# A change to a kernel

A Trainium2 kernel in raw Bass. Each change is traced through the code before it is run; then its result is given, and at the end why.

## The inputs

From the reference program:

~~~python
kernel_name = 'mk_sandwich_d1_jaxref_r2_9a5a61'
~~~

The reference program's inputs, by name, type and shape:

~~~text
L0_attn_x: float32 [2, 4096, 512]
L0_attn_w_qkv: float32 [1536, 512]
L0_attn_w_proj: float32 [512, 512]
L0_attn_b_proj: float32 [512]
L0_ffn_Wq: float32 [512, 512]
L0_ffn_Wk: float32 [512, 512]
L0_ffn_Wv: float32 [512, 512]
L0_ffn_Wqa: float32 [512, 64]
L0_ffn_Wqb: float32 [64, 512]
L0_ffn_Wka: float32 [512, 64]
L0_ffn_Wkb: float32 [64, 512]
L0_ffn_Wg1a: float32 [512, 16]
L0_ffn_Wg1b: float32 [16, 512]
L0_ffn_bg1: float32 [512]
L0_ffn_Wg2a: float32 [512, 16]
L0_ffn_Wg2b: float32 [16, 512]
L0_ffn_bg2: float32 [512]
L0_ffn_We: float32 [512, 4]
L0_ffn_Wga: float32 [512, 64]
L0_ffn_Wgb: float32 [64, 512]
L0_ffn_norm_w: float32 [64]
L0_ffn_Wo: float32 [512, 512]
~~~

## The kernel

This version passes the check below. Parts that the changes do not touch are left out, as marked.

~~~python
import concourse.bass as bass
from concourse import mybir
from contextlib import ExitStack
BATCH, SEQ, C = 2, 4096, 512
P = 128
KT = C // P
TILES = SEQ // P
GT = 4
GROUPS = TILES // GT
H1, D1 = 16, 32
H2, D2 = 8, 64
PAIRS = H2 // 2
NEXP = 4
REGION = 13316
PATHS = 1 + NEXP
LORA, GLR = 64, 16
ROW_G, ROW_ONE = LORA, LORA + 2 * GLR
HALF = P // 2
NORMALIZER = 16.0
EPS = 1e-5
EPS_Z = 1.1920928955078125e-07
W_SCALE = 64.0
QZ_SCALE = 64.0
TINY = 1e-30
LS_SCALE = 16.0
S_SCALE = 8.0
REGION2 = 13056
ACT_SET_LN_EXP = 6
CONSTS = {}
_at = 0
for _name, _n in (("ident", P), ("causal", P), ("centred", P), ("halves", 2), ("blocks", P),
                  ("score", NEXP), ("one_rows", 1),
                  ("take_low", 1), ("take_high", 1)):
    CONSTS[_name] = (_at, _at + _n)
    _at += _n
N_CONSTS = _at
L_COLS = 2 * P + NEXP
def sandwich_kernel(nc, x_d, wqkv_d, wproj_d, bproj_d, wb_d, wl_d, ws_d, wo_d, nw_d, consts_d, out_d):
    f32, f16 = mybir.dt.float32, mybir.dt.float16
    ALU = mybir.AluOpType
    ACT = mybir.ActivationFunctionType
    X = mybir.AxisListType.X
    q_d = nc.dram_tensor("q_cols", [BATCH * TILES, P, KT * P], f32, kind="Internal").ap()
# ... lines 44 to 48 left out
    with ExitStack() as ctx:
        def sb(name, *shape, dt=f32):
            return ctx.enter_context(nc.sbuf_tensor(name, [P, *shape], dt))
# ... lines 52 to 62 left out
        def const(name):
            a, b = CONSTS[name]
            return cst[:, a:b]
        ident, causal, centred, halves = const("ident"), const("causal"), const("centred"), const("halves")
        blocks, score, one_rows = const("blocks"), const("score"), const("one_rows")
# ... lines 68 to 73 left out
        cursor = [0, 0]
        def cut(*shape, own=0, dt=f32):
            n = 1
            for k in shape:
                n *= k
            words = n // 2 if dt == f16 else n
            a = (region, region2)[own][:, cursor[own]:cursor[own] + words]
            cursor[own] += words
            if dt == f16:
                a = a.bitcast(f16)
            if len(shape) == 1:
                return a
            names = "abcd"[:len(shape)]
            return a.rearrange(f"p ({' '.join(names)}) -> p {' '.join(names)}", **dict(zip(names, shape)))
        xn8 = cut(2 * GT, 2 * C, dt=f16)
        xT4 = cut(2, 2, KT, GT * P, dt=f16)
        q4 = cut(GT, KT, P)
        xf = cut(C)
        k16 = cut(2, C, dt=f16)
        assert cursor[0] <= REGION, cursor
        cursor[0] = 0
        moment = cut(KT, C)
        ctxT = cut(KT, P)
        cursor[0] = 2 * GT * C
        w_in = cut(KT, 2 * C)
        cursor[0] = 2 * GT * C
        mix_f = cut(KT, C)
        cursor[0] = 0
        qz, xn = cut(C), cut(2, C, dt=f16)
        xnT, qz16 = cut(2, KT, P, dt=f16), cut(2, KT, P, dt=f16)
        logit_s, lowf = cut(4), cut(2, P)
        low = cut(4, P, dt=f16)
        gch = cut(3 * C)
        logsig = cut(3, C)
        ls16 = gch[:, 0:2 * C].bitcast(f16).rearrange("p (x a b) -> p x a b", x=2, a=2)
        v, vm = cut(2, C), cut(NEXP, C)
        ep1, em1, ep2, em2 = cut(C), cut(C), cut(C), cut(C)
        q1g, k1g, q2g, k2g = ep1, em1, ep2, em2
        kd = cut(C)
        q1T, k1T, q2T, k2T = cut(PAIRS, P), cut(PAIRS, P), cut(PAIRS, P), cut(PAIRS, P)
        assert cursor[0] <= REGION, cursor
        qm = cut(NEXP, PAIRS, P, own=1)
        am1, am2 = cut(2, PAIRS, P, own=1), cut(2, PAIRS, P, own=1)
        state = cut(PAIRS, PATHS, P, own=1)
        carry = cut(PAIRS, PATHS, D2, own=1)
        sil, x1 = cut(2, C, own=1), cut(2, C, own=1)
# ... lines 120 to 155 left out
        psum = ctx.enter_context(nc.psum_tensor("psum", [P, 8, 512], f32))
        bank = [psum[:, i, :] for i in range(8)]
        bank16 = [x.bitcast(f16) for x in bank]
        sems = {}
        def S(name):
            if name not in sems:
                sems[name] = ctx.enter_context(nc.semaphore(name))
            return sems[name]
        CREDITS = {
# ... lines 165 to 179 left out
        def cur(n):
            return n + 2
        def prev(n):
            return n + 1
        def loads(n, p):
            return (n - p) * 8 + 16
        def wait_alone(eng, sem, value):
            eng.wait_ge(sem, value)
            eng.nop(nofuse=True)
        def whole(ap):
            return ap.rearrange("p a b -> p (a b)")
        def batches(eng):
            return eng.Fori(0, BATCH)
# ... lines 193 to 195 left out
            def load_tile(u, slot):
                sp.dma_start(x4[:, slot, :], x_t[bass.ds(u, 1), :, :].rearrange("a p c -> (a p) c")).then_inc(S(f"x4{slot}_in"), 16)
            def load(j, p):
                sp.dma_start(xb[:, p, :], x_p[bass.ds(j, 1), p, :, :].rearrange("a p c -> (a p) c")).then_inc(S(f"xb{p}_in"), 16)
                sp.dma_start(qb[:, p, :, :].rearrange("p a b -> p (a b)"),
                             q_p[bass.ds(j, 1), p, :, :].rearrange("a p c -> (a p) c")).then_inc(S(f"qb{p}_in"), 16)
            def store(j, p):
                wait_alone(sp, S("out_ok"), cur(j * 2 + p))
                sp.dma_start(out_p[bass.ds(j, 1), p, :, :].rearrange("a p c -> (a p) c"), ob[:, p, :]).then_inc(S(f"out{p}"), 16)
# ... lines 205 to 237 left out
        def _(pe):
# ... lines 239 to 242 left out
            def mm3(out, lhs, rhs, start, stop):
                mm(out, lhs(0), rhs(0), start=start, stop=False)
                mm(out, lhs(0), rhs(1), start=False, stop=False)
                return mm(out, lhs(1), rhs(0), start=False, stop=stop)
            def den(n, p, ahead=True):
                pe.wait_ge(S(f"qb{p}_in"), loads(n, p))
                if ahead:
                    pe.wait_ge(S("carry_ok"), n)
                for g in range(KT):
                    last = mm(bank[3][:, g * P:(g + 1) * P], kden[:, g, :], qb[:, p, g, :], start=True, stop=True)
                last.then_inc(S("den_pe"), 1)
            def y_mm(n):
                pe.wait_ge(S("qz_ok"), cur(n))
                mm(bank[3], ones16[0:HALF, :], bias16[0:HALF, :], start=True, stop=False)
                for g in range(KT):
                    last = mm3(bank[3], lambda x: qz16[:, x, g, :], lambda x: mix[:, x, g, :], False, g == KT - 1)
                last.then_inc(S("y_pe"), 1)
            def xn_transpose(n, again=True):
                pe.wait_ge(S("xn_ok"), cur(n))
                if again:
                    pe.wait_ge(S("out_ok"), n)
                for g in range(KT):
                    for part in range(2):
                        at = (part * KT + g) * P
                        last = nc.tensor.transpose(bank16[7][:, at:at + P], xn[:, part, g * P:(g + 1) * P], ident16[:, :])
                last.then_inc(S("t_pe"), 1)
# ... lines 269 to 278 left out
            def label_bc(n):
                pe.wait_ge(S("labi_ok"), cur(n))
                pe.wait_ge(S("am1_ok"), prev(n))
                mm(bank[0][:, 0:P], ones16[:, :], lab_i[:, :], start=True, stop=True).then_inc(S("rx_pe"), 1)
            def second(out, which, k):
                if which == 1:
                    return mm(out, low[:, 1, :], ws[:, 0, k, :], start=True, stop=True)
                h = slice(0, LORA) if which < 3 else slice(LORA, P)
                mm(out, low[:, which, :], ws[:, 0, k, :], start=True, stop=False)
                return mm(out, low[h, which, :], ws[h, 1, k, :], start=False, stop=True)
            def gates(n):
                pe.wait_ge(S("low_ok"), cur(n))
                pe.wait_ge(S("low0_ok"), cur(n))
                pe.wait_ge(S("am1_ok"), prev(n))
                pe.wait_ge(S("am2_ok"), prev(n))
                for k, which in ((0, 1), (1, 1), (2, 0)):
                    last = second(bank[4 + k], which, k)
                last.then_inc(S("g_pe"), 1)
            def wide(n, where, w0, done):
                for g in range(KT):
                    last = mm3(bank[where], lambda x: xnT[:, x, g, :], lambda x: wb[:, x, g, w0:w0 + C], g == 0, g == KT - 1)
                last.then_inc(S(done), 1)
            def project_v(n):
                pe.wait_ge(S("carry1_ok"), prev(n))
                wide(n, 1, 2 * C, "v_pe")
            def project_k2(n):
                pe.wait_ge(S("v_ok"), cur(n))
                second(bank[1], 3, 4).then_inc(S("k2_pe"), 1)
            def project_k(n):
                pe.wait_ge(S("mb_ok"), cur(n))
                for g in range(KT):
                    mm3(bank[0], lambda x: xnT[:, x, g, :], lambda x: wb[:, x, g, C:2 * C], g == 0, g == KT - 1)
            def project_q(n):
                pe.wait_ge(S("ls_ok"), cur(n))
                second(bank[4], 2, 3)
                wide(n, 5, 0, "q1_pe")
            def cumulate(n):
                pe.wait_ge(S("lsl_ok"), cur(n))
                pe.wait_ge(S("same_ok"), cur(n))
                pe.wait_ge(S("hm_ok"), cur(n))
                pe.wait_ge(S("kd_ok"), cur(n))
                pe.wait_ge(S("carry_ok"), prev(n))
                for gate, weights, done in ((0, centred16[:, :], "cum1_pe"), (1, same_d[:, :], "cum_pe")):
                    mm(bank[1 + gate], weights, ls16[:, 0, gate, :], start=True, stop=False)
                    mm(bank[1 + gate], weights, ls16[:, 1, gate, :], start=False, stop=True).then_inc(S(done), 1)
            def half_sums(n):
                pe.wait_ge(S("e1_ok"), cur(n))
                for pr in range(PAIRS):
                    f = slice(pr * P, (pr + 1) * P)
                    for x in range(2):
                        mm(bank[1][:, pr * 10:pr * 10 + 2], ls16[:, x, 0, f], halves16[:, :], start=(x == 0), stop=(x == 1))
                    for x in range(2):
                        last = mm(bank[1][:, pr * 10 + 2:pr * 10 + 10], ls16[:, x, 1, f],
                                  hm[:, :, :].rearrange("p e h -> p (e h)"), start=(x == 0), stop=(x == 1))
                last.then_inc(S("sum_pe"), 1)
            def transposes(n):
                pe.wait_ge(S("sil_ok"), cur(n))
                for src, where, ready in ((q1g, 5, "q1g_ok"), (k1g, 0, "k1g_ok"), (q2g, 4, "q2g_ok"), (k2g, 6, "k2g_ok")):
                    pe.wait_ge(S(ready), cur(n))
                    for g in range(PAIRS):
                        last = nc.tensor.transpose(bank[where][:, g * P:(g + 1) * P], src[:, g * P:(g + 1) * P], ident)
                    last.then_inc(S("tr_pe"), 1)
# ... lines 341 to 363 left out
            def inter(n):
                pe.wait_ge(S("out_ok"), prev(n))
                pe.wait_ge(S("state_ok"), cur(n))
                pe.wait_ge(S("qm_ok"), cur(n))
                for pr in range(PAIRS):
                    for path in range(PATHS):
                        q = q1T[:, pr, :] if path == 0 else qm[:, path - 1, pr, :]
                        last = mm(bank[7][:, pr * P:(pr + 1) * P], q, state[:, pr, path, :],
                                  start=(pr == 0 and path == 0), stop=False, skip_group_check=True)
                last.then_inc(S("inter_pe"), 1)
            def intra(n, p):
                pe.wait_ge(S("am_ok"), cur(n))
                for pr in range(PAIRS):
                    for odd in range(2):
                        h = 2 * pr + odd
                        last = mm(bank[7][:, h * D2:(h + 1) * D2], am1[:, odd, pr, :], v[:, p, h * D2:(h + 1) * D2],
                                  start=False, stop=True, skip_group_check=True)
                last.then_inc(S("o_pe"), 1)
            def og_transpose(n):
                pe.wait_ge(S("og_ok"), cur(n))
                for g in range(KT):
                    for part in range(2):
                        at = (part * KT + g) * P
                        last = nc.tensor.transpose(bank16[7][:, at:at + P], og16[:, part, g * P:(g + 1) * P], ident16[:, :])
                last.then_inc(S("og_pe"), 1)
            def out_mm(n):
                pe.wait_ge(S("ogT_ok"), cur(n))
                for g in range(KT):
                    last = mm3(bank[7], lambda x: ogT[:, x, g, :], lambda x: wo[:, x, g, :], g == 0, g == KT - 1)
                last.then_inc(S("wo_pe"), 1)
            def step(n, p, front=True, back=True, ahead=True):
                m, mp = n - 1, 1 - p
                if front:
                    low_rank(n)
                    project_v(n)
                    gates(n)
                    project_k2(n)
                    label_bc(n)
                if back:
                    inter(m)
                    intra(m, mp)
                if ahead:
                    den(n + 1, mp)
                if front:
                    project_k(n)
                    project_q(n)
                if back:
                    og_transpose(m)
                if front:
                    cumulate(n)
                if back:
                    out_mm(m)
                if front:
                    half_sums(n)
                if ahead:
                    y_mm(n + 1)
                if front:
                    transposes(n)
                    state_products(n, p, ahead)
                    scores(n, 0)
                if ahead:
# ... lines 425 to 438 left out
                def keys(g, p, t):
                    u = g * GT + t
                    pe.wait_ge(S("xT4_full"), cur(u))
                    pe.wait_ge(S("kl_ok"), prev(u))
                    for k in range(KT):
                        last = mm3(bank[2], lambda x: xT4[:, p, x, k, t * P:(t + 1) * P], lambda x: wqk[:, x, k, C:2 * C],
                                   k == 0, k == KT - 1)
                    last.then_inc(S("k_pe"), 1)
                def queries(g, p, m):
                    if m == 0:
                        pe.wait_ge(S("xT4_full"), g * GT + GT + 1)
                    pe.wait_ge(S("q_read"), g * KT + m + 1)
                    for k in range(KT):
                        last = mm3(bank[3], lambda x: wqk[:, x, k, m * P:(m + 1) * P], lambda x: xT4[:, p, x, k, :],
                                   k == 0, k == KT - 1)
                    last.then_inc(S("q_pe"), 1)
                def moments(g, p, t, first, final):
                    pe.wait_ge(S("kl_ok"), cur(g * GT + t))
                    for j in range(KT):
                        for x, y_, begins, ends in ((0, 0, True, False), (0, 1, False, False), (1, 0, False, True)):
                            last = mm(bank[4 + j], xn8[:, p * GT + t, x * C + j * P:x * C + (j + 1) * P], k16[:, y_, :],
                                      start=first and begins, stop=final and ends, skip_group_check=True)
                    last.then_inc(S("moment_pe"), 1)
                def group(g, p, first=False, ahead=True):
                    for t in range(GT):
                        keys(g, p, t)
                        if ahead:
                            transpose4(g + 1, 1 - p, t)
                        queries(g, p, t)
                        moments(g, p, t, first and t == 0, not ahead and t == GT - 1)
# ... lines 469 to 505 left out
        def _(act):
# ... lines 507 to 511 left out
            for k in range(KT):
                act.wait_ge(S(f"wqk{k}_in"), 16)
                ac(wqk[:, 0, k, :], w_in[:, k, :], ACT.Copy, scale=W_SCALE).then_inc(S("wqk_high"), 1)
            act.wait_ge(S("setup"), 1)
            def rstd_of(n, k, src, eps):
                ac(junk[:, :], src, ACT.Square, accum_out=ss[:, k, :]).then_inc(S(f"ss{k}_ok"), 1)
                act.wait_ge(S(f"ss{k}_ok"), n + 1)
                ac(lnv[:, k, :], ss[:, k, :], ACT.Ln, bias=eps[:, :], scale=1.0 / C).then_inc(S(f"lnv{k}_ok"), 1)
                act.wait_ge(S(f"lnv{k}_ok"), n + 1)
                ac(rstd[:, k, :], lnv[:, k, :], ACT.Exp, scale=-0.5).then_inc(S(f"rstd{k}"), 1)
            def to_cols(n, dst, where, k, done):
                act.wait_ge(S("tr_pe"), n * 4 + 2 + k)
                ac(dst.rearrange("p a b -> p (a b)"), bank[where], ACT.Copy).then_inc(S(done), 1)
            def ahead_centre(n, p):
                act.wait_ge(S(f"xb{p}_in"), loads(n, p))
                ac(junk[:, :], xb[:, p, :], ACT.Copy, scale=1.0 / C, accum_out=xmean[:, :]).then_inc(S("xmean_ok"), 1)
                act.wait_ge(S("xmean_ok"), n + 1)
                ac(xb[:, p, :], xb[:, p, :], ACT.Identity, bias=xmean[:, :], scale=-1.0).then_inc(S("xc_ok"), 1)
            def ahead_norm1(n):
                act.wait_ge(S("y_pe"), cur(n))
                rstd_of(n, 0, bank[3], eps_y)
            def ahead_norm2(n, p):
                act.wait_ge(S("x1_ok"), cur(n))
                rstd_of(n, 1, x1[:, p, :], zero_eps)
                act.wait_ge(S("rstd1"), n + 1)
                act.wait_ge(S("t_pe"), prev(n))
                ac(xn[:, 0], x1[:, p, :], ACT.Copy, scale=rstd[:, 1, :]).then_inc(S("xnh_ok"), 1)
            def ahead_full(n, p):
                act.wait_ge(S("t_pe"), cur(n))
                act.wait_ge(S("q1_pe"), prev(n))
                ac(xnT.rearrange("p x a b -> p (x a b)"), bank16[7], ACT.Copy).then_inc(S("xnT_ok"), 1)
                ac(x1[:, p, :], x1[:, p, :], ACT.Identity, bias=xmean[:, :]).then_inc(S("x1m_ok"), 1)
            def ahead_z(n):
                act.wait_ge(S("den_pe"), cur(n))
                ac(bank[3], bank[3], ACT.Ln, bias=eps_z[:, :]).then_inc(S("zln_ok"), 1)
                act.wait_ge(S("zln_ok"), n + 1)
                ac(bank[3], bank[3], ACT.Exp, scale=-1.0).then_inc(S("z_ok"), 1)
            def front_low(n):
                act.wait_ge(S("low_pe"), cur(n))
                act.wait_ge(S("low_ok"), prev(n))
                ac(lowf[:, 0, :], bank[7][:, 0:P], ACT.Identity, bias=one_rows, scale=1.0 / (W_SCALE * S_SCALE))
                ac(lowf[:, 1, :], bank[7][:, P:2 * P], ACT.Copy, scale=1.0 / (W_SCALE * S_SCALE)).then_inc(S("low1_ok"), 1)
                ac(logit_s, bank[7][:, 2 * P:2 * P + NEXP], ACT.Copy, scale=1.0 / W_SCALE).then_inc(S("low0_ok"), 1)
            def front_router(n):
                act.wait_ge(S("ldiff_ok"), n + 1)
                ac(lexp[:, :], ldiff[:, :], ACT.Exp, accum_out=lsum[:, :]).then_inc(S("lexp_ok"), 1)
            def front_gates(n, part):
                if part == 1:
                    act.wait_ge(S("abs_ok"), cur(n))
                    ac(gch, gch, ACT.Exp, scale=-1.0).then_inc(S("ex_ok"), 1)
                    act.wait_ge(S("ex_ok"), cur(n))
                    ac(gch, gch, ACT.Ln, bias=1.0).then_inc(S("ln_ok"), 1)
                    return
                act.wait_ge(S("g_pe"), cur(n))
                act.wait_ge(S("ls_ok"), prev(n))
                ac(gch, psum[:, 4:7, :].rearrange("p a b -> p (a b)"), ACT.Abs).then_inc(S("abs_ok"), 1)
            def front_sig_high(n):
                act.wait_ge(S("ls_ok"), cur(n))
                ac(ls16[:, 0].rearrange("p a b -> p (a b)"), logsig[:, 0:2, :].rearrange("p a b -> p (a b)"), ACT.Copy,
                   scale=LS_SCALE).then_inc(S("lsh_ok"), 1)
            def front_sig(n):
                ac(logsig[:, 2, :], logsig[:, 2, :], ACT.Exp).then_inc(S("sig_ok"), 1)
            def front_v(n, p):
                act.wait_ge(S("v_pe"), cur(n))
                ac(v[:, p, :], bank[1], ACT.Copy, scale=1.0 / W_SCALE).then_inc(S("v_ok"), 1)
            def front_ke(n):
                act.wait_ge(S("kd_ok"), cur(n))
                ac(kd, kd, ACT.Exp).then_inc(S("ke_ok"), 1)
            def front_exps(n):
                act.wait_ge(S("cum1_pe"), cur(n))
                act.wait_ge(S("tr_pe"), n * 4 + 1)
                act.wait_ge(S("u_pe"), prev(n))
                ac(ep1, bank[1], ACT.Exp, scale=1.0 / LS_SCALE)
                ac(em1, bank[1], ACT.Exp, scale=-1.0 / LS_SCALE).then_inc(S("e1_ok"), 1)
                act.wait_ge(S("cum_pe"), cur(n))
                ac(ep2, bank[2], ACT.Exp, scale=1.0 / LS_SCALE)
                ac(em2, bank[2], ACT.Exp, scale=-1.0 / LS_SCALE).then_inc(S("e2_ok"), 1)
            def front_exs(n, p):
                act.wait_ge(S("sum_pe"), cur(n))
                act.wait_ge(S("state_ok"), prev(n))
                ac(exs[:, p, :, :, :].rearrange("p a b c -> p (a b c)"), bank[1][:, 0:PAIRS * 10], ACT.Exp,
                   scale=1.0 / LS_SCALE).then_inc(S("exs_ok"), 1)
            def front_transposed(n):
                act.wait_ge(S("inter_pe"), prev(n))
                act.wait_ge(S("a_pe"), n * 2 + 1)
                to_cols(n, q1T, 5, 0, "q1T_ok")
                to_cols(n, k1T, 0, 1, "k1T_ok")
            def front_transposed2(n):
                act.wait_ge(S("qm_ok"), prev(n))
                to_cols(n, q2T, 4, 2, "q2T_ok")
                to_cols(n, k2T, 6, 3, "k2T_ok")
            def back_square(n):
                act.wait_ge(S("o_pe"), cur(n))
                act.wait_ge(S("og_ok"), prev(n))
                ac(osq[:, :], bank[7], ACT.Square).then_inc(S("osq_ok"), 1)
            def back_rms(n):
                act.wait_ge(S("oms_ok"), n + 2)
                ac(oln[:, :], oms[:, :], ACT.Ln, bias=zero_eps[:, :], scale=1.0 / D2).then_inc(S("oln_ok"), 1)
                act.wait_ge(S("oln_ok"), n + 1)
                ac(ors[:, :], oln[:, :], ACT.Exp, scale=-0.5).then_inc(S("ors_ok"), 1)
            def back_og(n):
                act.wait_ge(S("og_pe"), cur(n))
                act.wait_ge(S("wo_pe"), prev(n))
                ac(ogT[:, :, :, :].rearrange("p x a b -> p (x a b)"), bank16[7], ACT.Copy).then_inc(S("ogT_ok"), 1)
            def back_norm3(n):
                act.wait_ge(S("wo_pe"), cur(n))
                rstd_of(n, 2, bank[7], eps_scaled)
            def step(n, p, front=True, back=True, ahead=True):
                m = n - 1
                if front:
                    front_low(n)
                    front_v(n, p)
                    front_gates(n, 0)
                    front_router(n)
                    front_gates(n, 1)
                    front_ke(n)
                if ahead:
                    ahead_z(n + 1)
                if back:
                    back_square(m)
                if front:
                    front_sig_high(n)
                if back:
                    back_rms(m)
                if front:
                    front_sig(n)
                if back:
                    back_og(m)
                if front:
                    front_exps(n)
                if back:
                    back_norm3(m)
                if front:
                    front_exs(n, p)
                if ahead:
                    ahead_centre(n + 1, 1 - p)
                    ahead_norm1(n + 1)
                if front:
                    front_transposed(n)
                if ahead:
                    ahead_norm2(n + 1, 1 - p)
                if front:
# ... lines 654 to 656 left out
            with batches(act) as b:
                def norm_tile(u):
                    act.wait_ge(S("xmv_ok"), u + 1)
                    ac(lnv1[:, :], mv1[:, 1:2], ACT.Ln, bias=zero_eps[:, :]).then_inc(S("xlnv_ok"), 1)
                    act.wait_ge(S("xlnv_ok"), u + 1)
                    ac(rstd1[:, :], lnv1[:, :], ACT.Exp, scale=-0.5).then_inc(S("xrstd_ok"), 1)
                def full4(g, p, t):
                    act.wait_ge(S("xT4_pe"), cur(g * GT + t))
                    ac(xT4[:, p, :, :, t * P:(t + 1) * P].rearrange("p x k c -> p (x k) c"),
                       bank16[t % 2].rearrange("p (k c) -> p k c", k=2 * KT), ACT.Copy).then_inc(S("xT4_full"), 1)
                def key_high(u):
                    act.wait_ge(S("k_pe"), cur(u))
                    act.wait_ge(S("moment_pe"), prev(u))
                    act.wait_ge(S("kacc_ok"), prev(u))
                    ac(k16[:, 0, :], bank[2], ACT.Relu).then_inc(S("kh_ok"), 1)
                def query(g, m):
                    if m == 0:
                        act.wait_ge(S("q4_out"), g * (16 * GT) + 1)
                    act.wait_ge(S("q_pe"), g * KT + m + 2)
                    ac(q4[:, :, m, :], bank[3].rearrange("p (t c) -> p t c", t=GT), ACT.Relu,
                       scale=1.0 / W_SCALE).then_inc(S("q_read"), 1)
                def high(u, slot, moments_before=None):
                    act.wait_ge(S("xf_ok"), cur(u))
                    if moments_before is not None:
                        act.wait_ge(S("moment_pe"), prev(moments_before))
                    ac(xn8[:, slot, 0:C], xf, ACT.Copy).then_inc(S("xh_ok"), 1)
                def store_q(g):
                    wait_alone(act, S("q_read"), g * KT + KT + 1)
                    for t in range(GT):
                        act.dma_start(q_g[bass.ds(g, 1), t, :, :].rearrange("a p c -> (a p) c"),
                                      q4[:, t, :, :].rearrange("p a b -> p (a b)")).then_inc(S("q4_out"), 16)
# ... lines 688 to 739 left out
        def _(pool):
# ... lines 741 to 748 left out
            def then_step(instruction):
                instruction.then_inc(S("late_steps"), 1)
                prepared[0] += 1
                pool.wait_ge(S("late_steps"), prepared[0])
            def late(src, dst, scale, by, lo, hi):
                flat_to = dst.rearrange("p x a b -> p x (a b)")
                then_step(nc.gpsimd.tensor_scalar(src[:, lo:hi], src[:, lo:hi], by, scale, ALU.mult, ALU.mult))
                then_step(nc.gpsimd.tensor_scalar(flat_to[:, 0, lo:hi], src[:, lo:hi], 1.0, 1.0, ALU.mult, ALU.mult))
                then_step(nc.gpsimd.tensor_tensor(flat_to[:, 1, lo:hi], src[:, lo:hi], flat_to[:, 0, lo:hi], ALU.subtract))
            def row_sums(w, rows):
                half = C // 2
                tree = fold[:, 0:rows, :]
                then_step(nc.gpsimd.tensor_tensor(tree, w[:, :, 0:half], w[:, :, half:C], ALU.add))
                while half > 1:
                    half //= 2
                    then_step(nc.gpsimd.tensor_tensor(tree[:, :, 0:half], tree[:, :, 0:half], tree[:, :, half:2 * half], ALU.add))
                then_step(nc.gpsimd.tensor_scalar(wsum[:, 0:rows], tree[:, :, 0], 1.0 / C, 1.0, ALU.mult, ALU.mult))
            def centre_rows(w, rows):
                for g in range(rows):
                    then_step(nc.gpsimd.tensor_scalar(w[:, g, :], w[:, g, :], wsum[:, g:g + 1], 1.0, ALU.subtract, ALU.mult))
            def late_bias():
                row_sums(bproj[:, :].unsqueeze(1), 1)
                then_step(nc.gpsimd.tensor_scalar(bproj[:, :], bproj[:, :], wsum[:, 0:1], 2 * W_SCALE, ALU.subtract, ALU.mult))
                then_step(nc.gpsimd.tensor_scalar(bias16[:, :], bproj[:, :], 1.0, 1.0, ALU.mult, ALU.mult))
                low = slice(HALF // 2, HALF)
                then_step(nc.gpsimd.tensor_tensor(bias16[low, :], bproj[low, :], bias16[low, :], ALU.subtract))
# ... lines 775 to 791 left out
            def late_gates():
                gate_rows = ws_in[:, 0:2 * C]
                nc.gpsimd.tensor_scalar(gate_rows, whole(ws[:, 1, 0:2, :]), const("take_low"), 1.0, ALU.mult, ALU.mult)
                then_step(nc.gpsimd.tensor_scalar(whole(ws[:, 0, 0:2, :]), whole(ws[:, 0, 0:2, :]), const("take_high"), 1.0,
                                                  ALU.mult, ALU.mult))
                nc.gpsimd.tensor_tensor(whole(ws[:, 0, 0:2, :]), whole(ws[:, 0, 0:2, :]), gate_rows, ALU.add).then_inc(S("late_split"), 1)
                pool.wait_ge(S("late_split"), 1)
            def centre_projection(b, n):
                if n == 0:
                    wait_alone(pool, S("wproj_in"), b * 16 + 16)
                    row_sums(wproj, KT)
                else:
                    centre_rows(wproj, KT)
                    pool.sem_inc(S("wproj_ok"), 1)
            def load_context_weights():
                pool.dma_start(wv, wqkv_d[:, :, 2 * C:3 * C]).then_inc(S("wv_in"), 16)
                pool.dma_start(wproj, wproj_d).then_inc(S("wproj_in"), 16)
            def add_keys(u):
                pool.wait_ge(S("kl_ok"), cur(u))
                pool.wait_ge(S("kacc_ok"), prev(u))
                nc.gpsimd.tensor_tensor(kacc, kacc, k16, ALU.add).then_inc(S("kacc_ok"), 1)
            def back_qm(n):
                pool.wait_ge(S("q2T_ok"), cur(n))
                pool.wait_ge(S("mb_ok"), cur(n))
                pool.wait_ge(S("state_ok"), cur(n))
                pool.wait_ge(S("inter_pe"), prev(n))
                for e in range(NEXP):
                    last = nc.gpsimd.tensor_tensor(qm[:, e, :, :], q2T, mb[:, e, :].unsqueeze(1).to_broadcast([P, PAIRS, P]), ALU.mult)
                last.then_inc(S("qm_ok"), 1)
            def back_am(n):
                pool.wait_ge(S("am2_ok"), cur(n))
                pool.wait_ge(S("am1_ok"), cur(n))
                nc.gpsimd.tensor_tensor(am1[:, :, :, :], am1[:, :, :, :], am2[:, :, :, :], ALU.add).then_inc(S("am_ok"), 1)
            def front_vm(n, p):
                pool.wait_ge(S("v_ok"), cur(n))
                pool.wait_ge(S("hm_ok"), cur(n))
                wait_alone(pool, S("u_pe"), prev(n))
                for e in range(NEXP):
                    last = nc.gpsimd.tensor_scalar(vm[:, e, :], v[:, p, :], m4[:, e:e + 1], 1.0, ALU.mult, ALU.mult)
                last.then_inc(S("vm_ok"), 1)
            def front_k2(n):
                pool.wait_ge(S("kfac_ok"), n + 1)
                nc.gpsimd.tensor_tensor(kd.rearrange("p (h d) -> p h d", h=H2), kd.rearrange("p (h d) -> p h d", h=H2),
                                        kfac[:, :].unsqueeze(2).to_broadcast([P, H2, D2]), ALU.mult).then_inc(S("kr_ok"), 1)
                pool.wait_ge(S("e2_ok"), cur(n))
                pool.wait_ge(S("kr_ok"), cur(n))
                nc.gpsimd.tensor_tensor(k2g, kd, em2, ALU.mult).then_inc(S("k2g_ok"), 1)
            def front_state(n):
# ... lines 840 to 843 left out
                for odd, done in ((0, "state_half"), (1, "state_ok")):
# ... lines 845 to 847 left out
                    nc.gpsimd.tensor_tensor(state[h, :, :, h], carry[h, :, :, :],
                                            decay[h, :, :].unsqueeze(3).to_broadcast([D2, PAIRS, PATHS, D2]),
                                            ALU.mult).then_inc(S(done), 1)
            def step(n, p, front=True, back=True):
                if back:
                    back_qm(n - 1)
                    back_am(n - 1)
                if front:
                    front_vm(n, p)
                    front_k2(n)
                    front_state(n)
# ... lines 859 to 883 left out
        def _(dve):
# ... lines 885 to 903 left out
            def flat(ap):
                return ap.rearrange("p a b -> p (a b)")
            def heads(ap):
                return ap.rearrange("p (h d) -> p h d", h=H2)
            def wide(ap, n):
                return ap.unsqueeze(2).to_broadcast([ap.shape[0], ap.shape[1], n])
            def split(n, dst, src, high, done):
                ve.tensor_copy(dst[:, 0], src).then_inc(S(high), 1)
                dve.wait_ge(S(high), n + 1)
                ve.tensor_tensor(dst[:, 1], src, dst[:, 0], ALU.subtract).then_inc(S(done), 1)
            def ahead_residual(n, p, again=True):
                if again:
                    dve.wait_ge(S("out_ok"), n)
                dve.wait_ge(S("rstd0"), n + 1)
                dve.wait_ge(S("xc_ok"), cur(n))
                ve.scalar_tensor_tensor(x1[:, p, :], bank[3], rstd[:, 0, :], xb[:, p, :], ALU.mult, ALU.subtract).then_inc(S("x1_ok"), 1)
            def ahead_low(n, p):
                dve.wait_ge(S("xnh_ok"), cur(n))
                ve.scalar_tensor_tensor(xn[:, 1], x1[:, p, :], rstd[:, 1, :], xn[:, 0], ALU.mult, ALU.subtract).then_inc(S("xn_ok"), 1)
            def back_masks(n):
                dve.wait_ge(S("a_pe"), n * 2 + 2)
                dve.wait_ge(S("o_pe"), prev(n))
                for odd in range(2):
                    last = ve.tensor_tensor(am1[:, odd, :, :], bank[(0, 5)[odd]].rearrange("p (a b) -> p a b", a=PAIRS),
                                            causal.unsqueeze(1).to_broadcast([P, PAIRS, P]), ALU.mult)
                last.then_inc(S("am1_ok"), 1)
            def back_masks2(n):
                dve.wait_ge(S("a_pe"), n * 2 + 3)
                dve.wait_ge(S("am_ok"), prev(n))
                for odd in range(2):
                    last = ve.tensor_tensor(am2[:, odd, :, :], bank[(4, 6)[odd]].rearrange("p (a b) -> p a b", a=PAIRS),
                                            same_c[:, :].unsqueeze(1).to_broadcast([P, PAIRS, P]), ALU.mult)
                last.then_inc(S("am2_ok"), 1)
            def back_carry1(n):
                dve.wait_ge(S("u_pe"), cur(n))
                dve.wait_ge(S("state_ok"), cur(n))
                for odd in range(2):
                    h = slice(odd * D2, odd * D2 + D2)
                    last = ve.tensor_tensor(carry[h, :, 0, :], bank[1][h, :].rearrange("p (a b) -> p a b", a=PAIRS)[:, :, h],
                                            state[h, :, 0, h], ALU.add)
                last.then_inc(S("carry1_ok"), 1)
            def back_carry(n):
                for odd in range(2):
                    h = slice(odd * D2, odd * D2 + D2)
                    last = ve.tensor_tensor(carry[h, :, 1:PATHS, :], psum[h, 2:4, :].rearrange("p a (r e d) -> p (a r) e d", r=2, e=NEXP),
                                            state[h, :, 1:PATHS, h], ALU.add)
                last.then_inc(S("carry_ok"), 1)
            def front_low(n):
                dve.wait_ge(S("low1_ok"), cur(n))
                dve.wait_ge(S("q1_pe"), prev(n))
                up, down = slice(0, LORA), slice(LORA, P)
                g, g_low, g_copy = slice(ROW_G, ROW_ONE), slice(0, 2 * GLR), slice(2 * GLR, 4 * GLR)
                ve.tensor_copy(low[up, 0:4:2, :], lowf[up, :, :])
                ve.tensor_copy(low[down, 1:4:2, :], lowf[down, :, :])
                ve.tensor_copy(low[g_copy, 1, :], lowf[g, 0, :]).then_inc(S("lowh_ok"), 1)
                dve.wait_ge(S("lowh_ok"), n + 1)
                ve.tensor_tensor(low[g_low, 1, :], lowf[g, 0, :], low[g, 1, :], ALU.subtract)
                ve.tensor_tensor(low[down, 0:4:2, :], lowf[up, :, :], low[up, 0:4:2, :], ALU.subtract)
                ve.tensor_tensor(low[up, 3, :], lowf[down, 1, :], low[down, 3, :], ALU.subtract).then_inc(S("low_ok"), 1)
            def front_router(n):
                dve.wait_ge(S("low0_ok"), cur(n))
                ve.reduce_max(lmax[:, :], logit_s, X).then_inc(S("lmax_ok"), 1)
                dve.wait_ge(S("lmax_ok"), n + 1)
                ve.tensor_scalar(ldiff[:, :], logit_s, lmax[:, :], None, ALU.subtract).then_inc(S("ldiff_ok"), 1)
                dve.wait_ge(S("ldiff_ok"), n + 1)
                ve.scalar_tensor_tensor(lscore[:, :], ldiff[:, :], 0.0, score, ALU.is_equal, ALU.mult).then_inc(S("lscore_ok"), 1)
                dve.wait_ge(S("lscore_ok"), n + 1)
                ve.reduce_max(lab[:, :], lscore[:, :], X).then_inc(S("lab_ok"), 1)
                dve.wait_ge(S("lab_ok"), n + 1)
                dve.wait_ge(S("rx_pe"), prev(n))
                ve.tensor_scalar(lab_i[:, :], ident, lab[:, :], None, ALU.mult).then_inc(S("labi_ok"), 1)
                dve.wait_ge(S("vm_ok"), prev(n))
                ve.tensor_scalar(m4[:, :], score, lab[:, :], None, ALU.is_equal).then_inc(S("m4_ok"), 1)
                dve.wait_ge(S("m4_ok"), n + 1)
                dve.wait_ge(S("sum_pe"), prev(n))
                ve.tensor_tensor(hm[:, :, :], wide(m4[:, :], 2), halves.unsqueeze(1).to_broadcast([P, NEXP, 2]), ALU.mult).then_inc(S("hm_ok"), 1)
            def front_prob(n):
                dve.wait_ge(S("lexp_ok"), cur(n))
                ve.reciprocal(rr[:, :], lsum[:, :]).then_inc(S("rr_ok"), 1)
                dve.wait_ge(S("rr_ok"), n + 1)
                ve.tensor_scalar(rq[:, :], rr[:, :], D2 ** -0.5, None, ALU.mult).then_inc(S("rq_ok"), 1)
            def front_masks(n):
                dve.wait_ge(S("rx_pe"), cur(n))
# ... lines 987 to 994 left out
            def front_logsig(n):
                dve.wait_ge(S("ln_ok"), cur(n))
                dve.wait_ge(S("sum_pe"), prev(n))
                dve.wait_ge(S("sil_ok"), prev(n))
                ve.scalar_tensor_tensor(flat(logsig), psum[:, 4:7, :].rearrange("p a b -> p (a b)"), 0.0, gch,
                                        ALU.min, ALU.subtract).then_inc(S("ls_ok"), 1)
            def front_sil(n, p):
                dve.wait_ge(S("sig_ok"), cur(n))
                ve.tensor_tensor(sil[:, p, :], bank[6], logsig[:, 2, :], ALU.mult).then_inc(S("sil_ok"), 1)
            def front_lslow(n):
                dve.wait_ge(S("lsh_ok"), n + 1)
                ve.scalar_tensor_tensor(flat(ls16[:, 1]), flat(logsig[:, 0:2, :]), LS_SCALE, flat(ls16[:, 0]),
                                        ALU.mult, ALU.subtract).then_inc(S("lsl_ok"), 1)
            def front_kmax(n):
                dve.wait_ge(S("k2_pe"), cur(n))
                ve.reduce_max(kmax[:, :], heads(bank[1]), X).then_inc(S("kmax_ok"), 1)
            def front_kdiff(n):
                dve.wait_ge(S("kmax_ok"), n + 1)
                dve.wait_ge(S("kr_ok"), prev(n))
                dve.wait_ge(S("k2g_ok"), prev(n))
                ve.tensor_tensor(heads(kd), heads(bank[1]), wide(kmax[:, :], D2), ALU.subtract).then_inc(S("kd_ok"), 1)
            def front_kfac(n):
                dve.wait_ge(S("ke_ok"), cur(n))
                ve.reduce_sum(ksum[:, :], heads(kd), X).then_inc(S("ksum_ok"), 1)
                dve.wait_ge(S("ksum_ok"), n + 1)
                ve.reciprocal(krec[:, :], ksum[:, :]).then_inc(S("krec_ok"), 1)
                dve.wait_ge(S("krec_ok"), n + 1)
                ve.tensor_scalar(kfac[:, :], krec[:, :], rr[:, :], None, ALU.mult).then_inc(S("kfac_ok"), 1)
            def front_gated_1(n):
                dve.wait_ge(S("e1_ok"), cur(n))
                dve.wait_ge(S("q1_pe"), cur(n))
                ve.scalar_tensor_tensor(q1g, bank[5], D2 ** -0.5 / W_SCALE, ep1, ALU.mult, ALU.mult).then_inc(S("q1g_ok"), 1)
                ve.scalar_tensor_tensor(k1g, bank[0], 1.0 / W_SCALE, em1, ALU.mult, ALU.mult).then_inc(S("k1g_ok"), 1)
            def front_gated_q2(n):
                dve.wait_ge(S("e2_ok"), cur(n))
                dve.wait_ge(S("rq_ok"), n + 1)
                ve.scalar_tensor_tensor(q2g, bank[4], rq[:, :], ep2, ALU.mult, ALU.mult).then_inc(S("q2g_ok"), 1)
            def front_decay(n, p):
                dve.wait_ge(S("exs_ok"), cur(n))
                dve.wait_ge(S("state_ok"), prev(n))
                ve.tensor_tensor(decay[:, :, :], exs[:, 1 - p, :, :, 1], exs[:, p, :, :, 0], ALU.mult).then_inc(S("decay_ok"), 1)
            def ahead_qz(n, p):
                dve.wait_ge(S("z_ok"), cur(n))
                for g in range(KT):
                    last = ve.scalar_tensor_tensor(qz[:, g * P:(g + 1) * P], qb[:, p, g, :], ksum_q[:, g:g + 1],
                                                   bank[3][:, g * P:(g + 1) * P], ALU.mult, ALU.mult)
                last.then_inc(S("qzf_ok"), 1)
            def ahead_qz_split(n):
                dve.wait_ge(S("qzf_ok"), n + 1)
                dve.wait_ge(S("y_pe"), prev(n))
                split(n, qz16.rearrange("p x a b -> p x (a b)"), qz[:, :], "qzh_ok", "qz_ok")
            def back_norm(n):
                dve.wait_ge(S("osq_ok"), cur(n))
                ve.reduce_sum(oms[:, :], heads(osq[:, :]), X).then_inc(S("oms_ok"), 1)
            def back_normed(n, p):
                dve.wait_ge(S("ors_ok"), n + 1)
                ve.tensor_tensor(heads(og[:, :]), heads(bank[7]), wide(ors[:, :], D2), ALU.mult).then_inc(S("on_ok"), 1)
            def back_gated(n, p):
                dve.wait_ge(S("on_ok"), cur(n))
                ve.tensor_tensor(og[:, :], og[:, :], sil[:, p, :], ALU.mult).then_inc(S("ogf_ok"), 1)
            def back_split(n):
                dve.wait_ge(S("ogf_ok"), n + 1)
                dve.wait_ge(S("og_pe"), prev(n))
                split(n, og16[:, :, :], og[:, :], "ogh_ok", "og_ok")
            def back_out(n, p):
                dve.wait_ge(S(f"out{p}"), (n - p) * 8 + 1)
                dve.wait_ge(S("rstd2"), n + 1)
                dve.wait_ge(S("x1m_ok"), cur(n))
                ve.scalar_tensor_tensor(ob[:, p, :], bank[7], rstd[:, 2, :], x1[:, p, :], ALU.mult, ALU.add).then_inc(S("out_ok"), 1)
            def step(n, p, front=True, back=True, ahead=True):
                m, mp = n - 1, 1 - p
                if back:
                    back_masks(m)
                    back_carry1(m)
                    back_masks2(m)
                if front:
                    front_low(n)
                    front_router(n)
                if back:
                    back_carry(m)
                if front:
                    front_masks(n)
                    front_kmax(n)
                    front_kdiff(n)
                    front_prob(n)
                    front_logsig(n)
                if ahead:
                    ahead_qz(n + 1, mp)
                if back:
                    back_norm(m)
                if front:
                    front_lslow(n)
                if back:
                    back_normed(m, mp)
                    back_gated(m, mp)
                    back_split(m)
                if front:
                    front_kfac(n)
                    front_sil(n, p)
                if ahead:
                    ahead_qz_split(n + 1)
                if front:
                    front_gated_1(n)
                    front_gated_q2(n)
                if back:
                    back_out(m, mp)
                if front:
                    front_decay(n, p)
                if ahead:
                    ahead_residual(n + 1, mp)
                    ahead_low(n + 1, mp)
            with batches(dve) as b:
                dve.wait_ge(S("out_ok"), b * TILES + 1)
                def tile_stats(g, t):
                    u = g * GT + t
                    dve.wait_ge(S(f"x4{t}_in"), g * 16 + 16)
                    ve.bn_stats(st1[:, :], x4[:, t, :]).then_inc(S("xst_ok"), 1)
                    wait_alone(dve, S("xst_ok"), u + 1)
                    ve.bn_aggr(mv1[:, :], st1[:, :]).then_inc(S("xmv_ok"), 1)
                def tile_normed(g, p, t):
                    u = g * GT + t
                    dve.wait_ge(S("xrstd_ok"), u + 1)
                    ve.tensor_scalar(xf, x4[:, t, :], mv1[:, 0:1], rstd1[:, :], ALU.subtract, ALU.mult).then_inc(S("xf_ok"), 1)
                    dve.wait_ge(S("xf_ok"), cur(u))
                    dve.wait_ge(S("xh_ok"), cur(u))
                    ve.tensor_tensor(xn8[:, p * GT + t, C:2 * C], xf, xn8[:, p * GT + t, 0:C], ALU.subtract).then_inc(S("xn8_ok"), 1)
                def key_low(u):
                    dve.wait_ge(S("kh_ok"), cur(u))
                    ve.scalar_tensor_tensor(k16[:, 1, :], bank[2], 0.0, k16[:, 0, :], ALU.max, ALU.subtract).then_inc(S("kl_ok"), 1)
                def group(g, p, ahead=True, more=True):
                    for t in range(GT):
# ... lines 1126 to 1148 left out
                dve.wait_ge(S("ctx_pe"), b * 2 + 1)
                ve.tensor_scalar(ksum_c[:, :], bank[1][:, 0:KT], 1.0 / W_SCALE, None, ALU.mult).then_inc(S("ctx_ok"), 1)
                dve.wait_ge(S("ctx_ok"), b * 6 + 1)
                ve.tensor_tensor(kden[:, :, :], blocks.unsqueeze(1).to_broadcast([P, KT, P]), wide(ksum_c[:, :], P),
                                 ALU.mult).then_inc(S("ctx_ok"), 1)
                ve.tensor_scalar(ksum_q[:, :], ksum_c[:, :], TINY, QZ_SCALE, ALU.max, ALU.mult).then_inc(S("ctx_ok"), 1)
                ve.tensor_scalar(rk[:, :], ksum_c[:, :], TINY, None, ALU.max).then_inc(S("ctx_ok"), 1)
                dve.wait_ge(S("ctx_ok"), b * 6 + 4)
                ve.reciprocal(rk[:, :], rk[:, :]).then_inc(S("ctx_ok"), 1)
# ... lines 1158 to 1164 left out
                dve.wait_ge(S("mix_f_ok"), b + 1)
                ve.tensor_scalar(flat(mix[:, 0]), flat(mix_f), W_SCALE, None, ALU.mult).then_inc(S("mix_ok"), 1)
                n0 = b * TILES
                dve.wait_ge(S("mix_ok"), b * 2 + 1)
                ve.scalar_tensor_tensor(flat(mix[:, 1]), flat(mix_f), W_SCALE, flat(mix[:, 0]), ALU.mult, ALU.subtract).then_inc(S("mix_ok"), 1)
                dve.wait_ge(S("mix_ok"), b * 2 + 2)
                ahead_qz(n0, 0)
# ... lines 1172 to 1180 left out
def layouts(i):
    import numpy as np
    def tiles(w):
        return np.ascontiguousarray(w.reshape(w.shape[0] // P, P, w.shape[1]).transpose(1, 0, 2))
    a = {k: np.asarray(v) for k, v in i.items()}
    low = np.zeros((C, L_COLS), np.float32)
# ... lines 1187 to 1193 left out
    for gate, (w, bias) in enumerate((("L0_ffn_Wg1b", "L0_ffn_bg1"), ("L0_ffn_Wg2b", "L0_ffn_bg2"))):
# ... lines 1195 to 1201 left out
    def put(name, value):
        lo, hi = CONSTS[name]
        cst[:value.shape[0], lo:hi] = value
# ... lines 1205 to 1214 left out
    return {
# ... lines 1216 to 1223 left out
        "nw": np.ascontiguousarray(np.tile(a["L0_ffn_norm_w"], 2)[:, None]),
        "consts": cst,
    }
def kernel(**inputs):
# ... lines 1228 to 1232 left out
    args = [nc.dram_tensor(f"{n}_in", a.shape, mybir.dt.from_np(a.dtype), kind="ExternalInput").ap() for n, a in arrays.items()]
    out = nc.dram_tensor("out_rows", (BATCH * SEQ, C), mybir.dt.float32, kind="ExternalOutput").ap()
# ... lines 1235 to 1238 left out
~~~

## The check

Each version is built for the chip and then run in the instruction-level simulator with its race detector on. The run must end, and the outputs must be finite and agree with the reference within bounds. A version can fail by a data race, a semaphore race, a deadlock, NaN or inf, wrong values, a read of memory that it has not written, or a refusal by the build. The simulator fills memory that was never written with NaN and refuses most reads of bytes that still belong to an earlier tile.

## Change 1, to the kernel above

~~~diff
--- before.py
+++ after.py
@@ -11,7 +11,7 @@
 H2, D2 = 8, 64
 PAIRS = H2 // 2
 NEXP = 4
-REGION = 13316
+REGION = 13060
 PATHS = 1 + NEXP
 LORA, GLR = 64, 16
 ROW_G, ROW_ONE = LORA, LORA + 2 * GLR
@@ -24,6 +24,7 @@
 TINY = 1e-30
 LS_SCALE = 16.0
 S_SCALE = 8.0
+LOW_SCALE = 1.0 / (W_SCALE * S_SCALE)
 REGION2 = 13056
 ACT_SET_LN_EXP = 6
 CONSTS = {}
@@ -101,7 +102,7 @@
         cursor[0] = 0
         qz, xn = cut(C), cut(2, C, dt=f16)
         xnT, qz16 = cut(2, KT, P, dt=f16), cut(2, KT, P, dt=f16)
-        logit_s, lowf = cut(4), cut(2, P)
+        logit_s = cut(4)
         low = cut(4, P, dt=f16)
         gch = cut(3 * C)
         logsig = cut(3, C)
@@ -308,9 +309,10 @@
                 pe.wait_ge(S("mb_ok"), cur(n))
                 for g in range(KT):
                     mm3(bank[0], lambda x: xnT[:, x, g, :], lambda x: wb[:, x, g, C:2 * C], g == 0, g == KT - 1)
-            def project_q(n):
+            def project_q2(n):
                 pe.wait_ge(S("ls_ok"), cur(n))
                 second(bank[4], 2, 3)
+            def project_q1(n):
                 wide(n, 5, 0, "q1_pe")
             def cumulate(n):
                 pe.wait_ge(S("lsl_ok"), cur(n))
@@ -402,11 +404,13 @@
                 if back:
                     inter(m)
                     intra(m, mp)
+                if front:
+                    project_k(n)
+                    project_q2(n)
                 if ahead:
                     den(n + 1, mp)
                 if front:
-                    project_k(n)
-                    project_q(n)
+                    project_q1(n)
                 if back:
                     og_transpose(m)
                 if front:
@@ -548,10 +552,13 @@
                 ac(bank[3], bank[3], ACT.Exp, scale=-1.0).then_inc(S("z_ok"), 1)
             def front_low(n):
                 act.wait_ge(S("low_pe"), cur(n))
-                act.wait_ge(S("low_ok"), prev(n))
-                ac(lowf[:, 0, :], bank[7][:, 0:P], ACT.Identity, bias=one_rows, scale=1.0 / (W_SCALE * S_SCALE))
-                ac(lowf[:, 1, :], bank[7][:, P:2 * P], ACT.Copy, scale=1.0 / (W_SCALE * S_SCALE)).then_inc(S("low1_ok"), 1)
+                act.wait_ge(S("q1_pe"), prev(n))
+                up, down = slice(0, LORA), slice(LORA, P)
+                parts = bank[7][:, 0:2 * P].rearrange("p (x c) -> p x c", x=2)
                 ac(logit_s, bank[7][:, 2 * P:2 * P + NEXP], ACT.Copy, scale=1.0 / W_SCALE).then_inc(S("low0_ok"), 1)
+                ac(low[up, 0:4:2, :], parts[up], ACT.Copy, scale=LOW_SCALE)
+                ac(low[down, 1, :], parts[down, 0, :], ACT.Identity, bias=one_rows[down, :], scale=LOW_SCALE)
+                ac(low[down, 3, :], parts[down, 1, :], ACT.Copy, scale=LOW_SCALE).then_inc(S("low1_ok"), 1)
             def front_router(n):
                 act.wait_ge(S("ldiff_ok"), n + 1)
                 ac(lexp[:, :], ldiff[:, :], ACT.Exp, accum_out=lsum[:, :]).then_inc(S("lexp_ok"), 1)
@@ -625,8 +632,6 @@
                     front_router(n)
                     front_gates(n, 1)
                     front_ke(n)
-                if ahead:
-                    ahead_z(n + 1)
                 if back:
                     back_square(m)
                 if front:
@@ -635,6 +640,8 @@
                     back_rms(m)
                 if front:
                     front_sig(n)
+                if ahead:
+                    ahead_z(n + 1)
                 if back:
                     back_og(m)
                 if front:
@@ -950,16 +957,14 @@
                 last.then_inc(S("carry_ok"), 1)
             def front_low(n):
                 dve.wait_ge(S("low1_ok"), cur(n))
-                dve.wait_ge(S("q1_pe"), prev(n))
                 up, down = slice(0, LORA), slice(LORA, P)
                 g, g_low, g_copy = slice(ROW_G, ROW_ONE), slice(0, 2 * GLR), slice(2 * GLR, 4 * GLR)
-                ve.tensor_copy(low[up, 0:4:2, :], lowf[up, :, :])
-                ve.tensor_copy(low[down, 1:4:2, :], lowf[down, :, :])
-                ve.tensor_copy(low[g_copy, 1, :], lowf[g, 0, :]).then_inc(S("lowh_ok"), 1)
-                dve.wait_ge(S("lowh_ok"), n + 1)
-                ve.tensor_tensor(low[g_low, 1, :], lowf[g, 0, :], low[g, 1, :], ALU.subtract)
-                ve.tensor_tensor(low[down, 0:4:2, :], lowf[up, :, :], low[up, 0:4:2, :], ALU.subtract)
-                ve.tensor_tensor(low[up, 3, :], lowf[down, 1, :], low[down, 3, :], ALU.subtract).then_inc(S("low_ok"), 1)
+                parts = bank[7][:, 0:2 * P].rearrange("p (x c) -> p x c", x=2)
+                minus = (ALU.mult, ALU.subtract)
+                ve.scalar_tensor_tensor(low[down, 0:4:2, :], parts[up], LOW_SCALE, low[up, 0:4:2, :], *minus)
+                ve.scalar_tensor_tensor(low[g_low, 1, :], parts[g, 0, :], LOW_SCALE, low[g, 1, :], *minus)
+                ve.tensor_scalar(low[g_copy, 1, :], parts[g, 0, :], LOW_SCALE, None, ALU.mult)
+                ve.scalar_tensor_tensor(low[up, 3, :], parts[down, 1, :], LOW_SCALE, low[down, 3, :], *minus).then_inc(S("low_ok"), 1)
             def front_router(n):
                 dve.wait_ge(S("low0_ok"), cur(n))
                 ve.reduce_max(lmax[:, :], logit_s, X).then_inc(S("lmax_ok"), 1)
@@ -967,6 +972,7 @@
                 ve.tensor_scalar(ldiff[:, :], logit_s, lmax[:, :], None, ALU.subtract).then_inc(S("ldiff_ok"), 1)
                 dve.wait_ge(S("ldiff_ok"), n + 1)
                 ve.scalar_tensor_tensor(lscore[:, :], ldiff[:, :], 0.0, score, ALU.is_equal, ALU.mult).then_inc(S("lscore_ok"), 1)
+            def front_label(n):
                 dve.wait_ge(S("lscore_ok"), n + 1)
                 ve.reduce_max(lab[:, :], lscore[:, :], X).then_inc(S("lab_ok"), 1)
                 dve.wait_ge(S("lab_ok"), n + 1)
@@ -1068,8 +1074,9 @@
                     back_carry1(m)
                     back_masks2(m)
                 if front:
+                    front_router(n)
                     front_low(n)
-                    front_router(n)
+                    front_label(n)
                 if back:
                     back_carry(m)
                 if front:
@@ -1078,8 +1085,6 @@
                     front_kdiff(n)
                     front_prob(n)
                     front_logsig(n)
-                if ahead:
-                    ahead_qz(n + 1, mp)
                 if back:
                     back_norm(m)
                 if front:
@@ -1092,6 +1097,7 @@
                     front_kfac(n)
                     front_sil(n, p)
                 if ahead:
+                    ahead_qz(n + 1, mp)
                     ahead_qz_split(n + 1)
                 if front:
                     front_gated_1(n)
~~~

### Trace

1. The hunks, in diff order.
   - `REGION` goes from 13316 to 13060, and `LOW_SCALE` (1/512) is a new name.
   - `lowf` leaves the third layout of `region`.
   - PE: `project_q` is split into `project_q2` (bank 4) and `project_q1` (bank 5, `q1_pe`). `project_k` and `project_q2` now precede `den` (bank 3).
   - ACT: `front_low` writes `logit_s` first (`low0_ok`), then three pieces of `low` (`low1_ok`). It waits on `q1_pe` instead of `low_ok`.
   - ACT: `ahead_z` moves behind `front_sig`.
   - DVE: `front_low` reads bank 7 directly, and `lowh_ok` and its `q1_pe` wait go.
   - DVE: `front_router` is cut in two, with the tail `front_label` after `front_low`. `ahead_qz` moves down to `ahead_qz_split`.

2. Space, in words per partition.
   - Third layout: qz 512, xn 512, xnT 512, qz16 512 (2048); logit_s 4 (2052); low 256 (2308); gch 1536 (3844); logsig 1536 (5380); v 1024 (6404); vm 2048 (8452); four e-buffers 2048 (10500); kd 512 (11012); four transposed 2048 (13060).
   - The limit is 13060, so the assert holds exactly. The first layout needs 4096+4096+2048+512+512 = 11264, which also fits.

3. Do the shifted addresses open new overlaps between the phases of a batch?
   - `low` takes words 2052..2308, exactly the old `lowf` bytes, which ACT wrote at the same point after `low_pe`.
   - `kd` (10500..11012) now touches `xf` (10240..10752), and `q1T` (11012..11524) now touches `k16` (10752..11264).
   - In batch 1, DVE writes `xf` only after `dve.wait_ge(S("out_ok"), b * TILES + 1)`. The last `kd` reader is Pool, whose `k2g_ok` feeds PE's transposes, then the scores and masks, and finally that `out_ok`.
   - ACT writes `k16` after `k_pe`, whose matmuls follow the last `inter` on PE. The Trainium skill states that matmuls complete in program order, so `q1T` has been read by then.
   - Aliases cut in lines 120 to 155 are not printed. The listed overlaps are ordered.

4. May ACT overwrite `low` while something from the last tile still uses it?
   - PE reads `low` in `gates`, `project_k2` and `project_q2`, and all of these precede `project_q1`, which increments `q1_pe`.
   - ACT waits `q1_pe` at `prev(n)` = n+1. For n = 0 that is 1, the credit the old DVE wait with the same value already needed; n = 1 waits 2 and n = 31 waits 32.
   - DVE's writes to `low` in tile n-1 come before `low_ok`, which `gates(n-1)` awaits before `q1_pe`. The removed `low_ok` and DVE `q1_pe` waits are therefore carried by this chain: DVE starts behind `low1_ok`.

5. `logit_s` for the next tile: ACT overwrites it in `front_low(n)`. The last DVE read of tile n-1 is the `ldiff` subtraction, and ACT's `front_router(n-1)` waited `ldiff_ok` at n. That wait closes it.

6. Does DVE reading bank 7 collide with ACT or PE? The Trainium skill makes two engines in one bank and quadrant an error, reads included.
   - All four ACT reads of bank 7 precede or carry `low1_ok`, the skill calls the ScalarE queue strict FIFO, and DVE starts after `dve.wait_ge(S("low1_ok"), cur(n))`.
   - ACT's next bank 7 read is `back_square`, behind `o_pe`. PE's next bank 7 write in the step is `inter(m)`, after `gates`, which waits `low_ok` and `low0_ok`. `low_ok` sits on the last DVE instruction. No collision remains.

7. Are the values of `low` unchanged, and is every part written before it is read?
   - Index 0 and 2: rows 0-63 from ACT, rows 64-127 the DVE residual.
   - Index 1: rows 64-127 from ACT with the bias, rows 0-31 the residual, rows 32-63 the copy from `parts[g, 0, :]`.
   - Index 3: rows 64-127 from ACT, rows 0-63 the residual. All 128 rows of all four indices are filled.
   - The residual inputs `low[up, 0:4:2]`, `low[g, 1]` and `low[down, 3]` are all ACT writes, so no DVE instruction reads what its neighbour just wrote. Dropping `lowh_ok` is sound.
   - The scale 1/512 is a power of two, so recomputing the product gives the same fp32 value.
   - The bias is dropped for rows 64-95. `ROW_ONE` is 96, so the one belongs behind those rows. The filling of `one_rows` is in the unprinted part of `layouts`; the names agree.

8. Operand legality. Each DVE instruction takes at most one PSUM input, and none has two SBUF tensor inputs, so the quadrant hang cannot arise. Outputs are fp16 in SBUF. Start partitions are 0, 32 and 64. ACT's `one_rows[down, :]` is a [64,1] bias starting at the same partition 64 as its input.

9. Does the new order deadlock? A middle step with n = 5, m = 4:
   - PE stops at `project_k` (`mb_ok`) and `project_q2` (`ls_ok`). DVE reaches `front_logsig` through router, low, label, `back_carry`, masks, kmax, kdiff and prob. Those need `low0_ok`, `low1_ok`, `rx_pe`, `k2_pe`, `lexp_ok` and `ln_ok`. None needs `den`.
   - ACT reaches `front_sig` through `back_square` (`o_pe`, before `project_k`), `ls_ok`, and `oms_ok` from `back_norm`, which no longer sits behind `ahead_qz`. Then `ahead_z(6)` waits for `den_pe`, issued right after `project_q2`.
   - DVE passes `back_split`, kfac and sil, then `ahead_qz(6)` waits for `z_ok`. PE's `og_transpose` needs `og_ok` only, before that.
   - `back_og` gives `ogT_ok`, `front_exps` gives `e1_ok` before `half_sums`, and `y_mm(6)` gets `qz_ok`. No cycle.
   - The first step without `back` and the last without `front` drop links only.

10. Is bank 3 safe with the later `den`? `den(n+1)` waits `carry_ok` at n+1, which is `cur(n-1)`, so `back_carry`'s read of banks 2 and 3 is done. `y_mm` overwrites only after `qz_ok`, behind `ahead_qz`.
    Bank 4's new data is read by `front_gated_q2` after `front_gated_1` has waited `q1_pe`, which comes later on PE than `project_q2`.

11. `qb` is read later by `ahead_qz`. The reload waits of SP are not printed. `load` fills `xb` and `qb` together, and `xb` is still read by `ahead_residual`, which follows `ahead_qz` on DVE in both versions.

12. `front_label` finds `lscore` from `front_router` through its own wait at n+1. `lab`, `lab_i` and `m4` keep their waits.

13. Nothing followed to a failure. The riskiest new access is DVE's read of bank 7 beside ACT and ahead of `inter`. It is closed by `dve.wait_ge(S("low1_ok"), cur(n))` on one side and `pe.wait_ge(S("low_ok"), cur(n))` in `gates` on the other. What stays open is the unprinted aliases and `one_rows`. The forecast is that the version passes.

Verdict before the run: it passes the check (chance of passing: 87 in 100).

### Result

The version passed the check. It also gave the right result on a Trainium2 chip.

## Why change 1 passed

A near version failed with a data race:

~~~text
PsumBankConflict: PSUM bank conflict (core 0): DVE READ(psum) and the earlier Activation READ(psum) both use PSUM bank 7, partitions 0-31, and nothing orders them: the earlier instruction is Activation instruction #251 and engine DVE is only synchronized with Activation instructions through #250.
Prior Instruction I-2916 : ACT Activation out=[dt.float32@region_set+2048:[[13060, 128], [1, 4]]] in=[dt.float32@psum_set+3840:[[4096, 128], [1, 4]], 0, 0.015625, 0] func=ActivationFunctionType.Copy  update:S[low0_ok]++1
[cut]
~~~

From that version to this one:

~~~diff
--- before.py
+++ after.py
@@ -556,8 +556,8 @@
                 up, down = slice(0, LORA), slice(LORA, P)
                 parts = bank[7][:, 0:2 * P].rearrange("p (x c) -> p x c", x=2)
+                ac(logit_s, bank[7][:, 2 * P:2 * P + NEXP], ACT.Copy, scale=1.0 / W_SCALE).then_inc(S("low0_ok"), 1)
                 ac(low[up, 0:4:2, :], parts[up], ACT.Copy, scale=LOW_SCALE)
                 ac(low[down, 1, :], parts[down, 0, :], ACT.Identity, bias=one_rows[down, :], scale=LOW_SCALE)
                 ac(low[down, 3, :], parts[down, 1, :], ACT.Copy, scale=LOW_SCALE).then_inc(S("low1_ok"), 1)
-                ac(logit_s, bank[7][:, 2 * P:2 * P + NEXP], ACT.Copy, scale=1.0 / W_SCALE).then_inc(S("low0_ok"), 1)
             def front_router(n):
                 act.wait_ge(S("ldiff_ok"), n + 1)
@@ -973,4 +973,5 @@
                 dve.wait_ge(S("ldiff_ok"), n + 1)
                 ve.scalar_tensor_tensor(lscore[:, :], ldiff[:, :], 0.0, score, ALU.is_equal, ALU.mult).then_inc(S("lscore_ok"), 1)
+            def front_label(n):
                 dve.wait_ge(S("lscore_ok"), n + 1)
                 ve.reduce_max(lab[:, :], lscore[:, :], X).then_inc(S("lab_ok"), 1)
@@ -1074,6 +1075,7 @@
                     back_masks2(m)
                 if front:
+                    front_router(n)
                     front_low(n)
-                    front_router(n)
+                    front_label(n)
                 if back:
                     back_carry(m)
~~~

The weakest place is bank 7 in `front_low`. DVE now reads `parts` straight from PSUM, in the bank where ACT has just read all three of its column ranges. What keeps it right is the position of `ac(logit_s, bank[7][:, 2 * P:2 * P + NEXP], ...)`: it is issued first, so the last of the four ACT reads carries `low1_ok`. One wait, `dve.wait_ge(S("low1_ok"), cur(n))`, therefore covers all four, since the ScalarE queue is strict FIFO.

In the near version the `logit_s` copy came last, after the `low1_ok` instruction, and DVE ran `front_low` before `front_router`, the function that waits `low0_ok`. The message names that copy as instruction #251, updating `low0_ok`, and says DVE was synchronized only through #250, likely the `low1_ok` instruction. The DVE instruction is not printed; it is likely the first one reading `parts[up]`.

The message reports a case of the rule that the PSUM skill page gives: two unordered engines in one bank and quadrant conflict, read against read included, even on disjoint columns. The passing version also puts `front_router` first, so DVE waits `low0_ok` before `front_low` as well; that wait alone would order the copy (not run).

On the other side, `gates` waits `low_ok`, and `inter` follows it.

The trace in hindsight. Step 6 decided it: it counts four ACT reads that "precede or carry `low1_ok`", exactly the property the near version lacked.

One statement is false. Step 7 says "The bias is dropped for rows 64-95". In `low[64:96, 1]` ACT still adds it through `one_rows[down, :]`. It is dropped where DVE rereads those rows, for rows 0-63 of index 1, and also for rows 0-63 of part 0, so in index 0 and its residual. Step 3 also leaves out three new overlaps that the printed cuts give: `gch` with `ctxT` (2308..2560), `logsig` with `xn8` (3844..4096) and `em2` with `q4` (9988..10240).

The other numbers recount: 13060 and 11264 words, and `den(n+1)` waiting `carry_ok` at n+1.

Steps 3, 7 and 11 leaned on left-out lines: aliases, the filling of `one_rows`, and the reload waits of SP. The pass settles these for the check's inputs, and the chip's right result supports it.

To carry over. When an engine starts reading a PSUM bank directly, list every access of the other engines to that bank and quadrant, other columns and reads included. Check that the waits cover the last of them, as here, where `low1_ok` sits on the last ACT read.
